# Low-level signature features stacked along the contraction dimension for a two-matmul split-precision product, with expert index loads moved into the expert helpers

A Trainium2 kernel in raw Bass, reviewed for correctness before it was run.

## The reference

~~~python
import numpy as np
import jax
import jax.numpy as jnp
def _softmax(x, axis=-1):
    return jax.nn.softmax(x, axis=axis)
def _gelu(x):
    return jax.nn.gelu(x, approximate=True)
def _silu(x):
    return jax.nn.silu(x)
def _sigmoid(x):
    return jax.nn.sigmoid(x)
def _layernorm(x, axis=-1, eps=1e-05):
    m = jnp.mean(x, axis=axis, keepdims=True)
    v = jnp.var(x, axis=axis, keepdims=True)
    return (x - m) / jnp.sqrt(v + eps)
def _scatter_add(tgt, idx, src, axis=0):
    return tgt.at[idx].add(src)
def _segment_sum(src, seg, n):
    return jax.ops.segment_sum(src, seg, n)
kernel_name = 'mk_audio_tower_d1_tok_audfeat512_r4_056e57'
def setup_inputs(seed: int=0):
    np.random.seed(seed)
    _w = jnp.asarray
    def _rec_inputs():
        import jax
        import jax.numpy as jnp
        _rk = jax.random.key(seed)
        x = -0.00190633 + 1.00279 * jax.random.normal(jax.random.fold_in(_rk, 1), (64, 64, 7), jnp.float32)
        return x
    x = _rec_inputs()
    def _L0_tok_setup():
        import jax, jax.numpy as jnp
        import numpy as np
        SIG_DEPTH = 4
        def _outer(a, b):
            return (a[:, :, None] * b[:, None, :]).reshape(a.shape[0], -1)
        key = jax.random.key(seed)
        k1, k2 = jax.random.split(key)
        B, L, Cin = (64, 64, 7)
        out_dim = 128
        C = Cin + 1
        sig_channels = sum((C ** k for k in range(1, SIG_DEPTH + 1)))
        inp = jax.random.normal(k1, (B, L, Cin), dtype=jnp.float32)
        W = jax.random.normal(k2, (out_dim, sig_channels), dtype=jnp.float32) * 0.02
        b = jnp.zeros((out_dim,), dtype=jnp.float32)
        return {'inp': inp, 'W': W, 'b': b}
    _L0_tok_all = _L0_tok_setup()
    _L0_tok_in = {k: v for k, v in _L0_tok_all.items() if k in ('W', 'b')}
    del _L0_tok_all
    def _L0_attn_setup():
        import jax, jax.numpy as jnp
        import numpy as np
        HEADS = 8
        DIM_HEAD = 64
        NEG_MAX = -jnp.finfo(jnp.float32).max
        def _sn_weight(W, u, sigma):
            v = jax.lax.stop_gradient(W @ u)
            v = v / jnp.linalg.norm(v)
            u2 = jax.lax.stop_gradient(W.T @ v)
            u2 = u2 / jnp.linalg.norm(u2)
            v = jax.lax.stop_gradient(v)
            u2 = jax.lax.stop_gradient(u2)
            sig = jnp.einsum('c,cd,d->', v, W, u2)
            return W / sig * sigma
        key = jax.random.key(seed)
        ks = jax.random.split(key, 5)
        dim, inner = (128, HEADS * DIM_HEAD)
        x = jax.random.normal(ks[0], (4, 512, dim), dtype=jnp.float32)
        w_qkv = 0.02 * jax.random.normal(ks[1], (3 * inner, dim), dtype=jnp.float32)
        u_qkv = jax.random.normal(ks[2], (dim,), dtype=jnp.float32)
        u_qkv = u_qkv / jnp.linalg.norm(u_qkv)
        w_out = 0.02 * jax.random.normal(ks[3], (dim, inner), dtype=jnp.float32)
        b_out = jnp.zeros((dim,), dtype=jnp.float32)
        u_out = jax.random.normal(ks[4], (inner,), dtype=jnp.float32)
        u_out = u_out / jnp.linalg.norm(u_out)
        sigma_qkv = jnp.array(1.0, dtype=jnp.float32)
        sigma_out = jnp.array(1.0, dtype=jnp.float32)
        temperature = jnp.log(jnp.array(DIM_HEAD ** (-0.5), dtype=jnp.float32))
        return {'x': x, 'w_qkv': w_qkv, 'u_qkv': u_qkv, 'sigma_qkv': sigma_qkv, 'w_out': w_out, 'b_out': b_out, 'u_out': u_out, 'sigma_out': sigma_out, 'temperature': temperature}
    _L0_attn_all = _L0_attn_setup()
    _L0_attn_in = {k: v for k, v in _L0_attn_all.items() if k in ('w_qkv', 'u_qkv', 'sigma_qkv', 'w_out', 'b_out', 'u_out', 'sigma_out', 'temperature')}
    del _L0_attn_all
    def _L0_ffn_setup():
        import jax, jax.numpy as jnp
        import numpy as np
        E = 8
        K = 1
        D = 128
        I = 512
        B, T = (2, 512)
        key = jax.random.key(seed)
        ks = jax.random.split(key, 7)
        s = 0.02
        x = jax.random.normal(ks[0], (B, T, D), jnp.float32)
        gate_w = jax.random.normal(ks[1], (E, D), jnp.float32) * s
        w1 = jax.random.normal(ks[2], (E, I, D), jnp.float32) * s
        w2 = jax.random.normal(ks[3], (E, D, I), jnp.float32) * s
        w3 = jax.random.normal(ks[4], (E, I, D), jnp.float32) * s
        sw1 = jax.random.normal(ks[5], (I, D), jnp.float32) * s
        sw2 = jax.random.normal(ks[6], (D, I), jnp.float32) * s
        return {'x': x, 'gate_w': gate_w, 'w1': w1, 'w2': w2, 'w3': w3, 'sw1': sw1, 'sw2': sw2}
    _L0_ffn_all = _L0_ffn_setup()
    _L0_ffn_in = {k: v for k, v in _L0_ffn_all.items() if k in ('gate_w', 'w1', 'w2', 'w3', 'sw1', 'sw2')}
    del _L0_ffn_all
    return {'x': x, 'L0_tok_W': _L0_tok_in['W'], 'L0_tok_b': _L0_tok_in['b'], 'L0_attn_w_qkv': _L0_attn_in['w_qkv'], 'L0_attn_u_qkv': _L0_attn_in['u_qkv'], 'L0_attn_sigma_qkv': _L0_attn_in['sigma_qkv'], 'L0_attn_w_out': _L0_attn_in['w_out'], 'L0_attn_b_out': _L0_attn_in['b_out'], 'L0_attn_u_out': _L0_attn_in['u_out'], 'L0_attn_sigma_out': _L0_attn_in['sigma_out'], 'L0_attn_temperature': _L0_attn_in['temperature'], 'L0_ffn_gate_w': _L0_ffn_in['gate_w'], 'L0_ffn_w1': _L0_ffn_in['w1'], 'L0_ffn_w2': _L0_ffn_in['w2'], 'L0_ffn_w3': _L0_ffn_in['w3'], 'L0_ffn_sw1': _L0_ffn_in['sw1'], 'L0_ffn_sw2': _L0_ffn_in['sw2']}
def reference(x, L0_tok_W, L0_tok_b, L0_attn_w_qkv, L0_attn_u_qkv, L0_attn_sigma_qkv, L0_attn_w_out, L0_attn_b_out, L0_attn_u_out, L0_attn_sigma_out, L0_attn_temperature, L0_ffn_gate_w, L0_ffn_w1, L0_ffn_w2, L0_ffn_w3, L0_ffn_sw1, L0_ffn_sw2):
    import jax
    import jax.numpy as jnp
    def _L0_tok_ref(inp, W, b):
        import jax, jax.numpy as jnp
        import numpy as np
        SIG_DEPTH = 4
        def _outer(a, b):
            return (a[:, :, None] * b[:, None, :]).reshape(a.shape[0], -1)
        B, L, Cin = inp.shape
        t = jnp.broadcast_to(jnp.linspace(0.0, 1.0, L, dtype=inp.dtype)[None, :, None], (B, L, 1))
        x = jnp.concatenate([t, inp], axis=-1)
        C = Cin + 1
        d = SIG_DEPTH
        dx = jnp.transpose(x[:, 1:] - x[:, :-1], (1, 0, 2))
        init = tuple((jnp.zeros((B, C ** (k + 1)), x.dtype) for k in range(d)))
        def step(levels, v):
            e = [v]
            for k in range(1, d):
                e.append(_outer(e[-1], v) / (k + 1))
            new = []
            for k in range(d):
                acc = levels[k] + e[k]
                for i in range(k):
                    acc = acc + _outer(levels[i], e[k - 1 - i])
                new.append(acc)
            sig = jnp.concatenate(new, axis=-1)
            return (tuple(new), sig)
        _, sigs = jax.lax.scan(step, init, dx)
        sigs = jnp.transpose(sigs, (1, 0, 2))
        return sigs @ W.T + b
    def _L0_attn_ref(x, w_qkv, u_qkv, sigma_qkv, w_out, b_out, u_out, sigma_out, temperature):
        import jax, jax.numpy as jnp
        import numpy as np
        HEADS = 8
        DIM_HEAD = 64
        NEG_MAX = -jnp.finfo(jnp.float32).max
        def _sn_weight(W, u, sigma):
            v = jax.lax.stop_gradient(W @ u)
            v = v / jnp.linalg.norm(v)
            u2 = jax.lax.stop_gradient(W.T @ v)
            u2 = u2 / jnp.linalg.norm(u2)
            v = jax.lax.stop_gradient(v)
            u2 = jax.lax.stop_gradient(u2)
            sig = jnp.einsum('c,cd,d->', v, W, u2)
            return W / sig * sigma
        b, n, _ = x.shape
        Wq = _sn_weight(w_qkv, u_qkv, sigma_qkv)
        qkv = x @ Wq.T
        q, k, v = jnp.split(qkv, 3, axis=-1)
        def heads(t):
            return t.reshape(b, n, HEADS, DIM_HEAD).transpose(0, 2, 1, 3)
        q, k, v = (heads(q), heads(k), heads(v))
        dots = jnp.einsum('bhid,bhjd->bhij', q, k) * jnp.exp(temperature)
        eye = jnp.eye(n, dtype=bool)
        dots = jnp.where(eye, NEG_MAX, dots)
        attn = jax.nn.softmax(dots, axis=-1)
        out = jnp.einsum('bhij,bhjd->bhid', attn, v)
        out = out.transpose(0, 2, 1, 3).reshape(b, n, HEADS * DIM_HEAD)
        Wo = _sn_weight(w_out, u_out, sigma_out)
        return out @ Wo.T + b_out
    def _L0_ffn_ref(x, gate_w, w1, w2, w3, sw1, sw2):
        import jax, jax.numpy as jnp
        import numpy as np
        E = 8
        K = 1
        D = 128
        I = 512
        B, T = (2, 512)
        xf = x.reshape(-1, D)
        logits = xf @ gate_w.T
        wts, idx = jax.lax.top_k(logits, K)
        wts = jax.nn.softmax(wts, axis=-1)
        comb = jnp.einsum('nke,nk->ne', jax.nn.one_hot(idx, E, dtype=xf.dtype), wts)
        h = jax.nn.silu(jnp.einsum('nd,eid->nei', xf, w1)) * jnp.einsum('nd,eid->nei', xf, w3)
        y = jnp.einsum('nei,edi->nd', h * comb[:, :, None], w2)
        y = y + jax.nn.gelu(xf @ sw1.T, approximate=False) @ sw2.T
        return y.reshape(x.shape)
    h = _L0_tok_ref(x, L0_tok_W, L0_tok_b)
    h = h + _L0_attn_ref(_layernorm(h, axis=-1), L0_attn_w_qkv, L0_attn_u_qkv, L0_attn_sigma_qkv, L0_attn_w_out, L0_attn_b_out, L0_attn_u_out, L0_attn_sigma_out, L0_attn_temperature)
    h = h + _L0_ffn_ref(_layernorm(h, axis=-1), L0_ffn_gate_w, L0_ffn_w1, L0_ffn_w2, L0_ffn_w3, L0_ffn_sw1, L0_ffn_sw2)
    return h
_drawn_inputs = setup_inputs
def setup_inputs(seed=0):
    import zlib
    import numpy as np
    out = dict(_drawn_inputs(seed))
    spreads = {'L0_tok_b': (0.0, 0.8), 'L0_attn_b_out': (0.0, 0.8)}
    factors = {'L0_attn_w_qkv': 4.773,
     'L0_attn_u_qkv': 8.0,
     'L0_attn_w_out': 4.83,
     'L0_attn_u_out': 8.0,
     'L0_ffn_gate_w': 8.0,
     'L0_ffn_w1': 8.0,
     'L0_ffn_w2': 8.0,
     'L0_ffn_w3': 8.0,
     'L0_ffn_sw1': 8.0,
     'L0_ffn_sw2': 8.0}
    for name, (base, spread) in spreads.items():
        noise = np.random.default_rng([zlib.crc32(name.encode()), seed]).standard_normal(out[name].shape)
        drawn = base * np.exp(spread * noise) if base else spread * noise
        out[name] = jnp.asarray(drawn.astype(out[name].dtype))
    for name, factor in factors.items():
        out[name] = (out[name] * factor).astype(out[name].dtype)
    return out
~~~

## The kernel before

This version passed the check below.

Parts that the change does not touch are left out, as marked.

~~~python
from contextlib import ExitStack
import concourse.bass as bass
from concourse import mybir
F32 = mybir.dt.float32
F32R = mybir.dt.float32r
BF16 = mybir.dt.bfloat16
I32 = mybir.dt.int32
U32 = mybir.dt.uint32
ALU = mybir.AluOpType
ACT = mybir.ActivationFunctionType
AX = mybir.AxisListType.X
P = 128
SEQS, LEN, CHANNELS = 64, 64, 8
TILES = SEQS * LEN // P
DIM = 128
HEADS, HEAD_DIM = 8, 64
PAIRS = HEADS // 2
INNER = HEADS * HEAD_DIM
EXPERTS, HIDDEN = 8, 512
HC = HIDDEN // P
SORTED = TILES + EXPERTS - 1
ROW = DIM + 1
C2 = CHANNELS * CHANNELS
C3 = C2 * CHANNELS
LOW = 1 + CHANNELS + C2
UC = C3 // P
EPS = 1e-5
NO_TOKEN = 1 << 20
GROUP = 4
GROUPS = TILES // GROUP
LAST, LAST_BUT_ONE = TILES - 1, TILES - 2
FILL = SORTED // 3
SMALL_STEPS, NORM_STEPS, ROUTE_STEPS = 19, 10, 21
SQUARED_STEP = 6
def spread(ap, axis, shape):
    return ap.unsqueeze(axis).to_broadcast(shape)
def is_tile(i, t):
    return isinstance(i, int) and i == t
def build(nc, x_next, x_prev, w_low, w_high, tok_b, wqkv, u_qkv, wout_t, wout, u_out, b_out,
          scalars, gate_t, w13_t, w2_t, sw1_t, sw2_t, square, mask_c, steps, out):
    with ExitStack() as ctx:
        def sb(name, shape, dt=F32):
            return ctx.enter_context(nc.sbuf_tensor(name, shape, dt))
        def sem(name):
            return ctx.enter_context(nc.semaphore(name))
        x2T_dram = nc.dram_tensor("x2_columns", [P, TILES * P], F32, kind="Internal").ap()
        sorted_rows = nc.dram_tensor("sorted_rows", [SORTED * P, ROW], F32, kind="Internal").ap()
        tail = sb("tail", [P, 2 * HIDDEN])[:]
        x2 = sb("x2", [P, TILES, ROW])
        h = sb("h", [P, TILES, DIM])
        w13 = sb("w13", [P, EXPERTS, 2 * HIDDEN])
        whigh = sb("whigh", [P, 2, UC, CHANNELS * DIM], F32R)
        wlow = sb("wlow", [LOW, 2, CHANNELS * DIM], F32R)
        tokb = sb("tokb", [P, DIM])
        qkw = sb("qkw", [P, HEADS, DIM])
        vow = sb("vow", [P, 2, HEADS * DIM], F32R)
        def parts(flat, *sizes):
            at = 0
            for size in sizes:
                yield flat[:, at:at + size]
                at += size
        in_c = TILES * CHANNELS
        whigh_in, wqkv_sb, wlow_in = parts(
            w13[:].rearrange("p e n -> p (e n)"), UC * CHANNELS * DIM, 3 * INNER, CHANNELS * DIM)
        whigh_in = whigh_in.rearrange("p (c n) -> p c n", c=UC)
        wqkv_sb = wqkv_sb.rearrange("p (c d) -> p c d", d=DIM)
        wlow_in = wlow_in[0:LOW, :]
        e2, xn_in, xp_in, wout_sb, sw1_in = parts(
            h[:].rearrange("p t d -> p (t d)"), TILES * C2, in_c, in_c, INNER, HIDDEN)
        wu_terms, wtwu = e2[:, 0:4 * INNER], e2[:, 2 * INNER:4 * INNER]
        e2 = e2.rearrange("p (t a) -> p t a", a=C2)
        xn_in, xp_in = (t.rearrange("p (t c) -> p t c", c=CHANNELS) for t in (xn_in, xp_in))
        fill, t3, t4, v3 = parts(x2[:].rearrange("p t r -> p (t r)"), FILL * ROW, in_c, in_c, in_c)
        fill = fill.rearrange("p (t r) -> p t r", r=ROW)
        t3, t4, v3 = (t.rearrange("p (t c) -> p t c", c=CHANNELS) for t in (t3, t4, v3))
        uq = sb("uq", [P, DIM])
        woutT = sb("woutT", [P, PAIRS, DIM])
        uo = tail[:, 0:INNER]
        bout = sb("bout", [P, DIM])
        scal = sb("scal", [P, 3])
# ... lines 81 to 83 left out
        sq = sb("sq", [P, 5, P])
        ident, before, upto, below, ones = (sq[:, n, :] for n in range(5))
        ident_b = sb("ident_b", [P, P], BF16)
        mask = sb("mask", [P, C3], BF16)
        stepc = sb("stepc", [P, EXPERTS + TILES + SORTED])
        rev_expert = stepc[:, 0:EXPERTS]
        tile_edges = stepc[:, EXPERTS:EXPERTS + TILES]
        tile_index = stepc[:, EXPERTS + TILES:]
        v = sb("v", [P, TILES, CHANNELS])
        vh = sb("vh", [P, TILES, CHANNELS])
        levels = sb("levels", [P, TILES * (LOW + C2)])
        low = levels[:, 0:TILES * LOW].rearrange("p (t a) -> p t a", a=LOW)
        g3 = levels[:, TILES * LOW:].rearrange("p (t a) -> p t a", a=C2)
        e3 = sb("e3", [P, C3])
        g4 = sb("g4", [P, C3])
        low_tile = sb("low_tile", [P, LOW])
        uth = sb("uth", [P, UC, P], F32R)
        utl = sb("utl", [P, UC, P], F32R)
        lowth = sb("lowth", [LOW, P], F32R)
        lowtl = sb("lowtl", [LOW, P], F32R)
        z = sb("z", [P, CHANNELS, DIM])
        maskf = z[:].rearrange("p c d -> p (c d)")[:, 0:C3]
        z4 = sb("z4", [P, 4, DIM])
        z1 = sb("z1", [P, DIM])
        xn = sb("xn", [P, DIM])
        xT = sb("xT", [P, P])
        xTh = sb("xTh", [P, P], F32R)
        xTl = sb("xTl", [P, P], F32R)
        xqk = sb("xqk", [P, PAIRS, 2, 2, LEN])
# ... lines 113 to 129 left out
        def taker(*hosts):
            parts = [[t, 0] for t in hosts]
            def take(*shape):
                size = 1
                for n in shape:
# ... lines 135 to 183 left out
        B = [ctx.enter_context(nc.psum_tensor(f"bank{n}", [P, 512], F32)) for n in range(8)]
# ... lines 185 to 233 left out
        def _(sp):
# ... lines 235 to 237 left out
            for c in range(UC):
                sp.dma_start(whigh_in[:, c, :], w_high[:, c, :]).then_inc(ld_sig[c], 16)
            sp.dma_start(wlow_in, w_low).then_inc(ld_sig[UC], 16)
            sp.dma_start(wqkv_sb, wqkv).then_inc(ld_w, 16)
            sp.dma_start(woutT[:], wout_t).then_inc(ld_w, 16)
# ... lines 243 to 254 left out
            for n in range(SORTED // FILL):
                sp.dma_start(sorted_rows[n * FILL * P:(n + 1) * FILL * P, :].rearrange("(t p) r -> p t r", p=P),
                             fill).then_inc(fill_sent, 16)
            sp.wait_ge(w_lo, UC - 1)
            sp.wait_ge(w_lo_pool, 2)
            sp.wait_ge(norm_mm, 1)
            sp.wait_ge(ww_psum, 4)
            sp.dma_start(w13[:], w13_t).then_inc(ld_w13, 16)
            def spill(t):
                sp.wait_ge(x2T_sb, t + 1)
                sp.dma_start(x2T_dram[:, bass.ds(t * P, P)], x2t[:]).then_inc(x2T_sent, 16)
            def load_group(g):
                sp.dma_start(xg_in[:, g % 2, :], x2T_dram[:, g * GROUP * P:(g + 1) * GROUP * P]) \
# ... lines 268 to 292 left out
            with sp.Fori(2, SORTED - 2, 2) as j:
                for k in range(2):
                    sp.wait_ge(rT_psum, j + (k - 1))
                    sp.wait_ge(id_kept, j + (k - 1))
                    sp.dma_start(rows[:, k, :], sorted_rows[bass.ds((j + k) * P, P), :]).then_inc(rows_in[k], 16)
            sp.wait_ge(rT_psum, SORTED - 2)
            sp.wait_ge(id_kept, SORTED - 2)
            sp.dma_start(rows[:, 0, :], sorted_rows[(SORTED - 1) * P:SORTED * P, :]).then_inc(rows_in[0], 16)
        @block.gpsimd
        def _(pool):
            nc.gpsimd.memset(powers[:, 0:1], -0.5).then_inc(powers_set, 1)
            nc.gpsimd.memset(powers[:, 1:2], 0.5).then_inc(powers_set, 1)
            pool.wait_ge(powers_set, 2)
            nc.gpsimd.memset(pz[:], 0.0).then_inc(pads_zeroed, 1)
            nc.gpsimd.memset(fill[:, :, 0:DIM], 0.0)
            nc.gpsimd.memset(fill[:, :, DIM:ROW].bitcast(I32), NO_TOKEN).then_inc(filled, 1)
            G = nc.gpsimd
            def level3(s, first=False):
                if not first:
                    pool.wait_ge(u4_psum, s)
                shape = [P, 1, C2, CHANNELS]
                def by3(t):
                    return t[:].rearrange("p (o a c) -> p o a c", o=1, c=CHANNELS)
                G.tensor_tensor(by3(e3), spread(low[:, bass.ds(s, 1), 1 + CHANNELS:LOW], 3, shape),
                                spread(v[:, bass.ds(s, 1), :], 2, shape), ALU.mult)
                G.tensor_tensor(by3(g4), spread(g3[:, bass.ds(s, 1), :], 3, shape),
                                spread(vh[:, bass.ds(s, 1), :], 2, shape), ALU.mult).then_inc(e3_ready, 1)
            def add_channels(s):
                pool.wait_ge(z_sb, 2 * s + 2)
# ... lines 322 to 330 left out
            def iteration(i, f, u, acc):
# ... lines 332 to 336 left out
                if u:
                    add_channels(i + 2)
            def remainder(out_, x_, hi):
                G.tensor_tensor(out_, x_, hi.bitcast(F32), ALU.subtract).then_inc(w_lo_pool, 1)
            pool.wait_ge(small, 5)
            G.tensor_tensor(g3.rearrange("p t (a c) -> p t a c", c=CHANNELS),
                            spread(t4, 3, [P, TILES, CHANNELS, CHANNELS]),
                            spread(v3, 2, [P, TILES, CHANNELS, CHANNELS]), ALU.mult).then_inc(g3_outer, 1)
            pool.wait_ge(small, 13)
            level3(0, True)
            pool.wait_ge(w_hi, UC)
            remainder(whigh[:, 1, UC - 1, :], whigh_in[:, UC - 1, :], whigh[:, 0, UC - 1, :])
            pool.wait_ge(w_hi, UC + 1)
            remainder(wlow[:, 1, :], wlow_in, wlow[:, 0, :])
            pool.wait_ge(ld_w, 32)
            pool.wait_ge(ld_sn, 64)
            pool.wait_ge(s2_psum, 4)
            G.tensor_tensor(wu_terms[:, 0:3 * INNER].rearrange("p (c d) -> p c d", d=DIM), wqkv_sb,
                            spread(uq[:], 1, [P, 3 * INNER // P, DIM]), ALU.mult)
            G.tensor_tensor(wu_terms[:, 3 * INNER:], wout_sb, uo, ALU.mult).then_inc(wu_ready, 1)
            level3(1)
            add_channels(0)
            root(0, ln1, 0)
            level3(2)
            pool.wait_ge(norm_step, SQUARED_STEP)
            G.tensor_tensor(fac[:, 2:4], fac[:, 2:4], powers[:, 1:2].to_broadcast([P, 2]), ALU.pow) \
                .then_inc(norm_root, 1)
            pool.wait_ge(small, SMALL_STEPS)
# ... lines 365 to 381 left out
            for j in range(SORTED):
                pool.wait_ge(y_done, j + 1)
                nc.gpsimd.indirect_dma_start(
                    out=out[:, :], out_offset=bass.IndirectOffsetOnAxis(ap=ids[:, j:j + 1], axis=0),
                    in_=y[:, j % 2, :], in_offset=None, bounds_check=TILES * P - 1, oob_is_err=False,
                    compute_op=ALU.add).then_inc(y_sent[j % 2], 16)
            pool.wait_ge(y_sent[0], 16 * ((SORTED + 1) // 2))
            pool.wait_ge(y_sent[1], 16 * (SORTED // 2))
        @block.scalar
        def _(a):
            A = nc.scalar
            for c in range(UC):
                a.wait_ge(ld_sig[c], 16)
                A.copy(whigh[:, 0, c, :], whigh_in[:, c, :]).then_inc(w_hi, 1)
            a.wait_ge(ld_sig[UC], 16)
            A.copy(wlow[:, 0, :], wlow_in).then_inc(w_hi, 1)
            a.wait_ge(ld_sn, 64)
            A.activation(fac[:, 0:1], scal[:, 2:3], ACT.Exp).then_inc(exp_temp, 1)
            def low_features(s, first=False):
                if not first:
                    a.wait_ge(u4_psum, s)
                A.copy(low_tile[:], low[:, bass.ds(s, 1), :].rearrange("p o a -> p (o a)")).then_inc(low_ready, 1)
            def features_hi(s):
                a.wait_ge(u4_psum, s + 1)
                A.copy(uth[:].rearrange("p c t -> p (c t)"), B[0][:]).then_inc(u4_hi, 1)
                A.copy(lowth[:], B[3][0:LOW, 0:P]).then_inc(u4_hi, 1)
            def x_hi(t):
                a.wait_ge(xT_psum, t + 1)
                A.copy(xTh[:], B[3][:, 2 * P:3 * P]).then_inc(xT_hi, 1)
                A.copy(xT[:], B[3][:, 2 * P:3 * P]).then_inc(xT_hi, 1)
            def x2_transposed(t, first=False):
                a.wait_ge(x2T_psum, t + 1)
                if not first:
                    a.wait_ge(x2T_sent, 16 * t)
                A.copy(x2t[:], B[4][:, 0:P]).then_inc(x2T_sb, 1)
            def keep_x2(t):
                a.wait_ge(x2_ready, t + 1)
                A.copy(x2[:, bass.ds(t, 1), 0:DIM].rearrange("p o d -> p (o d)"), x2n[:]).then_inc(x2_kept, 1)
            def iteration(i, f, acc, prev=True, second=False):
                for n in range(2):
# ... lines 422 to 444 left out
                a.wait_ge(p_psum, i + 1)
                A.copy(pz[0:LEN, :, :, 0, :],
                       B[6][0:LEN, :].rearrange("k (c h q) -> k c h q", c=PAIRS, h=2)).then_inc(pA_sb, 1)
                if prev:
                    x2_transposed(i - 1, second)
                if f:
                    features_hi(i + 3)
                if is_tile(i, LAST):
                    gelus(1, 1, range(1, 2))
                    a.wait_ge(up_psum, HC)
                    x_group_hi(2, 0)
            for n in range(2):
                a.wait_ge(ww_psum, n + 1)
                A.copy(qkw[:, 4 * n:4 * n + 4, :].rearrange("p h d -> p (h d)"), B[6 + n][:]).then_inc(qkw_sb, 1)
            a.wait_ge(small, 13)
            low_features(0, True)
            features_hi(0)
            low_features(1)
            features_hi(1)
            for n in range(2):
                a.wait_ge(ww_psum, n + 3)
                A.copy(vow[:, 0, n * 512:(n + 1) * 512], B[5 - n][:]).then_inc(ww_hi, 1)
            low_features(2)
            x_hi(0)
            features_hi(2)
            a.wait_ge(norm_step, NORM_STEPS)
            a.wait_ge(pads_zeroed, 1)
            a.wait_ge(small, SMALL_STEPS)
            a.wait_ge(ld_sw, 32)
            A.copy(sw1[:, 0, :], sw1_in).then_inc(sw_hi, 1)
            a.wait_ge(fill_sent, 16 * (SORTED // FILL))
            iteration(0, True, True, False)
            iteration(1, True, True, True, True)
            with a.Fori(2, TILES - 3) as i:
                iteration(i, True, True)
            iteration(TILES - 3, False, True)
            def x_group_hi(g, k):
                a.wait_ge(xg_loaded[k], (g - k) * 8 + 16)
                A.copy(xgh[k], xg_in[:, k, :]).then_inc(xg_hi, 1)
            def gelus(g, k, chunks=range(HC)):
                for c in chunks:
                    a.wait_ge(up_psum, g * HC + (c + 1))
                    A.activation(gelu[k][c], B[c][:], ACT.Gelu).then_inc(gelu_done, 1)
            a.wait_ge(y_psum, 2 * TILES)
            x_group_hi(0, 0)
            iteration(TILES - 2, False, True)
# ... lines 491 to 497 left out
            with a.Fori(2, GROUPS - 3, 2) as g:
                for k in range(2):
# ... lines 500 to 502 left out
                    for m in range(2):
                        e = (g + (k - 2)) * 2 + m
                        A.copy(w1h[:, bass.ds(e, 1), :].rearrange("p o n -> p (o n)"),
                               w13[:, bass.ds(e, 1), 0:HIDDEN].rearrange("p o n -> p (o n)")).then_inc(w1_hi, 1)
            for k in range(2):
                a.wait_ge(down_psum, GROUPS - 3 + k)
# ... lines 509 to 512 left out
            def rows_transposed(j, k):
                a.wait_ge(rT_psum, j + 1)
                nc.scalar.copy(rowsTh[:, k, :], B[7 * k][:, 0:P]).then_inc(rT_hi, 1)
                nc.scalar.copy(rowsT[:, k, :], B[7 * k][:, 0:P]).then_inc(rT_hi, 1)
            def result(j, k, reused=True):
                a.wait_ge(ed_psum, j + 1)
                if reused:
                    a.wait_ge(y_sent[k], (j - k) * 8)
                nc.scalar.copy(y[:, k, :], B[6][:, 0:DIM]).then_inc(y_done, 1)
            rows_transposed(0, 0)
            rows_transposed(1, 1)
# ... lines 524 to 538 left out
        def _(d):
            V = nc.vector
# ... lines 541 to 546 left out
            def after(n):
                d.wait_ge(small, n)
            def remainder(out_, x_, hi, done):
                return V.tensor_tensor(out_, x_, hi.bitcast(F32), ALU.subtract).then_inc(done, 1)
            def outer(out_, left, right):
# ... lines 552 to 584 left out
            for c in range(UC - 1):
                d.wait_ge(w_hi, c + 1)
                remainder(whigh[:, 1, c, :], whigh_in[:, c, :], whigh[:, 0, c, :], w_lo)
            def one(ap):
# ... lines 589 to 591 left out
            def layer_norm(n, done, t, src, dst):
# ... lines 593 to 601 left out
                return finish
            def weigh(s, half, first=False):
                cs = slice(half * 4, half * 4 + 4)
                d.wait_ge(y_psum, 2 * s + (half + 1))
                if half == 0 and not first:
                    d.wait_ge(tree, 3 * s - 2)
# ... lines 608 to 610 left out
            def tile_h(t):
                return one(h[:, bass.ds(t, 1), :])
            def first_norm(t):
                d.wait_ge(h_psum, t + 1)
# ... lines 615 to 617 left out
                layer_norm(0, ln1, t, tile_h(t), xn[:])().then_inc(xn_ready, 1)
                V.tensor_tensor(tile_h(t), tile_h(t), bout[:], ALU.add).then_inc(h_biased, 1)
            def x_lo(t):
                d.wait_ge(xT_hi, 2 * t + 2)
                remainder(xTl[:], B[3][:, 2 * P:3 * P], xTh[:], xT_lo)
            def features_lo(s):
                d.wait_ge(u4_hi, 2 * s + 2)
                remainder(utl[:].rearrange("p c t -> p (c t)"), B[0][:], uth[:].rearrange("p c t -> p (c t)"),
                          u4_lo)
                remainder(lowtl[:], B[3][0:LOW, 0:P], lowth[:], u4_lo)
            def residual(t):
                d.wait_ge(att_psum, t + 1)
                d.wait_ge(h_biased, t + 1)
                V.scalar_tensor_tensor(tile_h(t), B[7][:, 0:DIM], fac[:, 6:7], tile_h(t), ALU.mult, ALU.add) \
                    .then_inc(h2_done, 1)
            def second_norm(t, first=False):
                if not first:
                    d.wait_ge(x2_kept, t)
                    d.wait_ge(x2T_psum, t)
# ... lines 637 to 640 left out
            def keep_logits(t):
                d.wait_ge(lg_psum, t + 1)
                V.tensor_copy(one(logits[:, bass.ds(t, 1), :]), B[4][:, P:P + EXPERTS]).then_inc(lg_sb, 1)
            def x_group_lo(g, k):
                d.wait_ge(xg_hi, g + 1)
                remainder(xgl[k], xg_in[:, k, :], xgh[k], xg_lo)
            def iteration(i, f, u, acc, prev=True):
# ... lines 648 to 659 left out
                d.wait_ge(exp_done, i + 1)
                V.reduce_sum(rinv[:, 0, :], prob[:], axis=AX).then_inc(summed, 1)
                d.wait_ge(summed, 2 * i + 1)
                V.reciprocal(rinv[:, 1, :], rinv[:, 0, :]).then_inc(summed, 1)
# ... lines 664 to 686 left out
            d.wait_ge(ld_c, 80)
            V.tensor_copy(ident_b[:], ident).then_inc(consts_cast, 1)
            V.tensor_copy(mask[:], maskf).then_inc(consts_cast, 1)
            nq = 3 * INNER // P
# ... lines 691 to 805 left out
            def keep_ids(j, k):
                d.wait_ge(rows_in[k], (j - k) * 8 + 16)
                V.tensor_copy(ids[:, bass.ds(j, 1)], rows[:, k, DIM:ROW].bitcast(U32)).then_inc(id_kept, 1)
            def gate(j, k):
                d.wait_ge(silu_done, j + 1)
# ... lines 811 to 836 left out
        def _(pe):
            T = nc.tensor
            def mm(out_, lhsT, rhs, start=True, stop=True):
                return T.matmul(out_, lhsT, rhs, start=start, stop=stop)
            def col(c, n=P):
# ... lines 842 to 845 left out
            pe.wait_ge(small, 1)
            mm(B[1][:, 0:TILES * CHANNELS], before, v[:].rearrange("p t c -> p (t c)")).then_inc(s1_psum, 1)
            per = 512 // C2
            for n in range(TILES // per):
# ... lines 850 to 853 left out
            def weight_products(banks, left, right):
                for n in range(2):
                    rows_ = slice(n * HEAD_DIM, (n + 1) * HEAD_DIM)
                    for c in range(PAIRS):
                        last = mm(banks[n][:, col(c)], wqkv_sb[rows_, left + c, :], right[rows_, c, :])
                    last.then_inc(ww_psum, 1)
            def norm_columns():
                nq = 3 * INNER // P
                pe.wait_ge(norm_step, 1)
                pe.wait_ge(qkw_sb, 2)
                for c in range(nq):
                    mm(B[6][0:1, 0:DIM], wu[:, c:c + 1], wqkv_sb[:, c, :], c == 0, c == nq - 1)
                mm(B[7][0:1, :], wu[:, nq:nq + 1], wout_sb).then_inc(norm_mm, 1)
            def features(s, part, read=True):
                if part == 0:
                    pe.wait_ge(e3_ready, s + 1)
                for c in range(2 * part, 2 * part + 2):
                    T.matmul(B[0][:, col(c)], g4[:, col(c)], ident, is_transpose=True, start=True, stop=False)
                    mm(B[0][:, col(c)], e3[:, col(c)], before, False, True)
                if part == 1:
                    pe.wait_ge(low_ready, s + 1)
                    if read:
                        pe.wait_ge(xT_lo, s - 1)
                    T.transpose(B[3][0:LOW, 0:P], low_tile[:], ident).then_inc(u4_psum, 1)
            def project(s, lo, hi, first=False):
                if lo == 0:
                    if not first:
                        pe.wait_ge(z_sb, 2 * s)
                    pe.wait_ge(u4_hi, 2 * s + 2)
                    pe.wait_ge(u4_lo, 2 * s + 2)
                for n in range(lo, hi):
                    half_, c = divmod(n, UC + 1)
                    if first and half_ == 0:
                        pe.wait_ge(w_lo if c < UC - 1 else w_lo_pool, c + 1 if c < UC - 1 else c - UC + 2)
                    bank, cols = B[1 + half_][:], col(half_, 512)
                    if c < UC:
                        uh, ul, wh_, wl_ = uth[:, c, :], utl[:, c, :], whigh[:, 0, c, cols], whigh[:, 1, c, cols]
                    else:
                        uh, ul, wh_, wl_ = lowth[:], lowtl[:], wlow[:, 0, cols], wlow[:, 1, cols]
                    mm(bank, uh, wh_, c == 0, False)
                    mm(bank, uh, wl_, False, False)
                    last = mm(bank, ul, wh_, False, c == UC)
                    if c == UC:
                        last.then_inc(y_psum, 1)
            def accumulate(s):
                pe.wait_ge(tree, 3 * s + 3)
                mm(B[3][:, P:P + DIM], upto, z1[:]).then_inc(h_psum, 1)
            def x_columns(t):
                pe.wait_ge(xn_ready, t + 1)
                T.transpose(B[3][:, 2 * P:3 * P], xn[:], ident).then_inc(xT_psum, 1)
            def three(out_, lhs, rhs):
                mm(out_, lhs[0], rhs[0], True, False)
                mm(out_, lhs[0], rhs[1], False, False)
                return mm(out_, lhs[1], rhs[0], False, True)
            def x2_columns(t):
                pe.wait_ge(x2_ready, t + 1)
                T.transpose(B[4][:, 0:P], x2n[:], ident).then_inc(x2T_psum, 1)
            def router(t):
                pe.wait_ge(x2T_sb, t + 1)
                mm(B[4][:, P:P + EXPERTS], x2t[:], gateT[:]).then_inc(lg_psum, 1)
            def up(g, k, chunks=range(HC), first=False):
                pe.wait_ge(xg_lo, g + 1)
                for c in chunks:
                    if not first:
                        pe.wait_ge(gelu_done, g * HC + (c + 1 - HC))
                    three(B[c][:], [sw1[:, n, col(c)] for n in range(2)], (xgh[k], xgl[k])) \
                        .then_inc(up_psum, 1)
            def down(g, k, tiles=range(GROUP), first=False):
                pe.wait_ge(gelu_done, (g + 1) * HC)
                if not first:
# ... lines 924 to 928 left out
                if GROUP - 1 in tiles:
                    last.then_inc(down_psum, 1)
            def iteration(i, f, u, acc, prev=True):
                x = (xTh[:], xTl[:])
# ... lines 933 to 935 left out
                for hd in range(HEADS):
                    by_pair = B[5 + hd // 4][:].rearrange("p (c s h q) -> p c h s q", c=2, s=2, h=2)
                    last = mm(by_pair[:, hd // 2 % 2, hd % 2, :, :], qkw[:, place(hd), :], xT[:])
                    if hd % 4 == 3:
                        last.then_inc(g_psum, 1)
                pe.wait_ge(xT_lo, i + 1)
                if prev:
# ... lines 943 to 952 left out
                for c in range(PAIRS):
                    for s in range(2):
                        last = mm(B[4][:, col(2 * c + s, LEN)],
                                  xqk[:, c, s, :, :].rearrange("p h q -> p (h q)"),
                                  xT[:, col(s, LEN)], False, c == PAIRS - 1 and s == 1)
                last.then_inc(s_psum, 1)
                if u:
                    project(i + 2, 2, 5)
# ... lines 961 to 974 left out
                for c in range(PAIRS):
                    last = T.transpose(B[6][:, col(c)], prob[:, 2 * c:2 * c + 2, :].rearrange("p s k -> p (s k)"),
                                       ident)
                last.then_inc(p_psum, 1)
                if prev:
                    x2_columns(i - 1)
# ... lines 981 to 987 left out
                for hd in range(HEADS):
                    last = mm(B[7][:, 0:DIM], pz[:, hd // 2, hd % 2, :, :].rearrange("k s q -> k (s q)"),
                              xvo[:, place(hd), :], hd == 0, hd == HEADS - 1)
                last.then_inc(att_psum, 1)
                if prev:
                    router(i - 1)
# ... lines 994 to 1001 left out
            pe.wait_ge(small, 15)
            features(0, 1, False)
            project(0, 0, 10, True)
            features(1, 0)
            features(1, 1, False)
            pe.wait_ge(small, SMALL_STEPS)
            weight_products((B[5], B[4]), 2 * PAIRS, woutT)
            norm_columns()
            pe.wait_ge(u4_hi, 4)
            pe.wait_ge(u4_lo, 4)
            accumulate(0)
            project(1, 0, 10)
            pe.wait_ge(norm_step, 5)
            mm(B[6][:, 256:260], ones, nrm[:]).then_inc(norm_mm, 1)
            x_columns(0)
            features(2, 0)
            features(2, 1)
            pe.wait_ge(consts_cast, 2)
            pe.wait_ge(ww_lo, 2)
# ... lines 1021 to 1033 left out
            mm(B[4][:, 0:TILES * EXPERTS], below, oh[:].rearrange("p t e -> p (t e)"))
            mm(B[7][:, 0:TILES * EXPERTS], ones, oh[:].rearrange("p t e -> p (t e)")).then_inc(rank_psum, 1)
            down(1, 1, first=True)
            with pe.Fori(2, GROUPS - 3, 2) as g:
# ... lines 1038 to 1042 left out
            down(GROUPS - 2, 0)
            down(GROUPS - 1, 1)
            def expert(j):
                return pe.value_load(exp_i[0:1, bass.ds(j, 1)], min_val=0, max_val=EXPERTS - 1)
            def rows_in_columns(j, k, first=False):
                pe.wait_ge(rows_in[k], (j - k) * 8 + 16)
                if not first:
                    pe.wait_ge(rT_lo, j - 1)
                T.transpose(B[7 * k][:, 0:P], rows[:, k, 0:DIM], ident).then_inc(rT_psum, 1)
            def expert_up(j, k, e, first=False):
                if not first:
                    pe.wait_ge(hid_done, j - 1)
                pe.wait_ge(rT_hi, 2 * j + 2)
                hi, lo, w3 = (w[:, bass.ds(e, 1), cols].rearrange("p o i -> p (o i)") for w, cols in
                              ((w1h, col(0, HIDDEN)), (w1l, col(0, HIDDEN)), (w13, col(1, HIDDEN))))
                mm(B[2 + 2 * k][:], rowsT[:, k, :], w3)
                pe.wait_ge(rT_lo, j + 1)
                three(B[1 + 2 * k][:], (rowsTh[:, k, :], rowsTl[:, k, :]), (hi, lo)).then_inc(eu_psum, 1)
            def hidden_in_columns(j, k, first=False):
                pe.wait_ge(hid_done, j + 1)
                if not first:
                    pe.wait_ge(hT_sb, j)
                for c in range(HC):
                    last = T.transpose(B[5][:, col(c)], hid[:, k, col(c)], ident)
                last.then_inc(hT_psum, 1)
            def expert_down(j, k, e, first=False):
                pe.wait_ge(hT_sb, j + 1)
                if not first:
                    pe.wait_ge(y_done, j)
                for c in range(HC):
                    last = mm(B[6][:, 0:DIM], hidT[:, k, c, :],
                              w2[:, bass.ds(e, 1), c, :].rearrange("p o d -> p (o d)"), c == 0, c == HC - 1)
                last.then_inc(ed_psum, 1)
            pe.wait_ge(pos_ready, 2)
            pe.wait_ge(added, GROUPS)
            pe.wait_ge(ld_w2, 16)
            pe.wait_ge(w1_lo, EXPERTS)
            rows_in_columns(0, 0, True)
            rows_in_columns(1, 1, True)
            expert_up(0, 0, expert(0), True)
            expert_up(1, 1, expert(1), True)
            hidden_in_columns(0, 0, True)
            rows_in_columns(2, 0)
            expert_up(2, 0, expert(2))
            hidden_in_columns(1, 1)
            rows_in_columns(3, 1)
            expert_down(0, 0, expert(0), True)
            done = SORTED - 3 - (SORTED - 3 - 2) % 4
            with pe.Fori(2, done - 3, 4) as j:
                e_up = expert(j + 1)
                for n in range(4):
                    k = n % 2
                    expert_up(j + (n + 1), 1 - k, e_up)
                    hidden_in_columns(j + n, k)
                    rows_in_columns(j + (n + 2), k)
                    e_down = expert(j + (n - 1))
                    if n < 3:
                        e_up = expert(j + (n + 2))
                    expert_down(j + (n - 1), 1 - k, e_down)
            for j in range(done, SORTED + 1):
                if j + 1 < SORTED:
                    expert_up(j + 1, (j + 1) % 2, expert(j + 1))
                if j < SORTED:
                    hidden_in_columns(j, j % 2)
                if j + 2 < SORTED:
                    rows_in_columns(j + 2, j % 2)
                expert_down(j - 1, (j - 1) % 2, expert(j - 1))
_IN = ["x_next", "x_prev", "w_low", "w_high", "tok_b", "wqkv", "u_qkv", "wout_t", "wout", "u_out",
       "b_out", "scalars", "gate_t", "w13_t", "w2_t", "sw1_t", "sw2_t", "square", "mask_c", "steps"]
def kernel(x, L0_tok_W, L0_tok_b, L0_attn_w_qkv, L0_attn_u_qkv, L0_attn_sigma_qkv, L0_attn_w_out,
           L0_attn_b_out, L0_attn_u_out, L0_attn_sigma_out, L0_attn_temperature, L0_ffn_gate_w,
           L0_ffn_w1, L0_ffn_w2, L0_ffn_w3, L0_ffn_sw1, L0_ffn_sw2):
    import numpy as np
    import concourse.bacc as bacc
    from concourse.bass_utils import run_bass_kernel_spmd
    time = np.arange(LEN, dtype=np.float32) * (np.float32(1) / np.float32(LEN - 1))
    path = np.concatenate([np.broadcast_to(time[None, :, None], (SEQS, LEN, 1)), np.asarray(x)], axis=-1)
    def tokens(a):
        padded = np.zeros((SEQS, LEN, CHANNELS), np.float32)
        padded[:, :LEN - 1] = a
        return padded.reshape(TILES, P, CHANNELS).transpose(1, 0, 2)
    def on_all(a):
        a = np.asarray(a)
        return np.broadcast_to(a.reshape(1, -1), (P, a.size))
    w = np.asarray(L0_tok_W).reshape(DIM, LOW + C3, CHANNELS).transpose(1, 2, 0).reshape(LOW + C3, -1)
    w1, w2, w3 = np.asarray(L0_ffn_w1), np.asarray(L0_ffn_w2), np.asarray(L0_ffn_w3)
    wqkv, wout = np.asarray(L0_attn_w_qkv), np.asarray(L0_attn_w_out)
    n = np.arange(P)
    same = n[:, None] // LEN == n[None, :] // LEN
    key = np.arange(C3) % LEN
    masked = (key[None, :] == n[:, None] % LEN) | (key[None, :] == LEN - 1)
    arrays = {
        "x_next": tokens(path[:, 1:]),
        "x_prev": tokens(path[:, :-1]),
        "w_low": w[:LOW],
        "w_high": w[LOW:].reshape(UC, P, -1).transpose(1, 0, 2),
        "tok_b": on_all(L0_tok_b),
        "wqkv": wqkv.reshape(-1, P, DIM).transpose(1, 0, 2),
        "u_qkv": on_all(L0_attn_u_qkv),
        "wout_t": wout.T.reshape(PAIRS, P, DIM).transpose(1, 0, 2),
        "wout": wout,
        "u_out": on_all(L0_attn_u_out),
        "b_out": on_all(L0_attn_b_out),
        "scalars": np.stack([np.broadcast_to(np.asarray(s), (P,)) for s in
                             (L0_attn_sigma_qkv, L0_attn_sigma_out, L0_attn_temperature)], axis=1),
        "gate_t": np.asarray(L0_ffn_gate_w).T,
        "w13_t": np.concatenate([w1, w3], axis=1).transpose(2, 0, 1),
        "w2_t": w2.reshape(EXPERTS, DIM, HC, P).transpose(3, 0, 2, 1),
        "sw1_t": np.asarray(L0_ffn_sw1).T,
        "sw2_t": np.asarray(L0_ffn_sw2).T.reshape(HC, P, DIM).transpose(1, 0, 2),
        "square": np.stack([n[:, None] == n[None, :], same & (n[:, None] < n[None, :]),
# ... lines 1154 to 1161 left out
    args = [nc.dram_tensor(k, arrays[k].shape, F32, kind="ExternalInput").ap() for k in _IN]
    out = nc.dram_tensor("out", (TILES * P, DIM), F32, kind="ExternalOutput").ap()
# ... lines 1164 to 1167 left out
~~~

## The change

The token projection multiplies 73 low-level features by their weights as hi·hi, hi·lo and lo·hi, three matmuls per half. The change places repeated copies of the features on the partition dimension, 64 second-level features three times and nine others three times at a step of 16. Some copies become remainders in place, and the weight rows are laid out to match, so two matmuls of 128 and 105 rows give the same sum. It also moves the expert index load inside `expert_up` and `expert_down`, so the loop no longer carries indices between calls.

~~~diff
--- before.py
+++ after.py
@@ -21,9 +21,12 @@
 SORTED = TILES + EXPERTS - 1
 ROW = DIM + 1
 C2 = CHANNELS * CHANNELS
 C3 = C2 * CHANNELS
-LOW = 1 + CHANNELS + C2
+FEW = 1 + CHANNELS
+LOW = FEW + C2
+FEW_STEP = 16
+STACKED = C2 + 2 * FEW_STEP + FEW
 UC = C3 // P
 EPS = 1e-5
 NO_TOKEN = 1 << 20
 GROUP = 4
@@ -49,9 +52,9 @@
         x2 = sb("x2", [P, TILES, ROW])
         h = sb("h", [P, TILES, DIM])
         w13 = sb("w13", [P, EXPERTS, 2 * HIDDEN])
         whigh = sb("whigh", [P, 2, UC, CHANNELS * DIM], F32R)
-        wlow = sb("wlow", [LOW, 2, CHANNELS * DIM], F32R)
+        wlow = sb("wlow", [P, 2, CHANNELS * DIM], F32R)
         tokb = sb("tokb", [P, DIM])
         qkw = sb("qkw", [P, HEADS, DIM])
         vow = sb("vow", [P, 2, HEADS * DIM], F32R)
         def parts(flat, *sizes):
@@ -60,12 +63,12 @@
                 yield flat[:, at:at + size]
                 at += size
         in_c = TILES * CHANNELS
         whigh_in, wqkv_sb, wlow_in = parts(
-            w13[:].rearrange("p e n -> p (e n)"), UC * CHANNELS * DIM, 3 * INNER, CHANNELS * DIM)
+            w13[:].rearrange("p e n -> p (e n)"), UC * CHANNELS * DIM, 3 * INNER, 2 * CHANNELS * DIM)
         whigh_in = whigh_in.rearrange("p (c n) -> p c n", c=UC)
         wqkv_sb = wqkv_sb.rearrange("p (c d) -> p c d", d=DIM)
-        wlow_in = wlow_in[0:LOW, :]
+        wlow_in = wlow_in.rearrange("p (s n) -> p s n", s=2)
         e2, xn_in, xp_in, wout_sb, sw1_in = parts(
             h[:].rearrange("p t d -> p (t d)"), TILES * C2, in_c, in_c, INNER, HIDDEN)
         wu_terms, wtwu = e2[:, 0:4 * INNER], e2[:, 2 * INNER:4 * INNER]
         e2 = e2.rearrange("p (t a) -> p t a", a=C2)
@@ -95,13 +98,12 @@
         low = levels[:, 0:TILES * LOW].rearrange("p (t a) -> p t a", a=LOW)
         g3 = levels[:, TILES * LOW:].rearrange("p (t a) -> p t a", a=C2)
         e3 = sb("e3", [P, C3])
         g4 = sb("g4", [P, C3])
-        low_tile = sb("low_tile", [P, LOW])
+        low_tile = sb("low_tile", [P, 2 * P])
         uth = sb("uth", [P, UC, P], F32R)
         utl = sb("utl", [P, UC, P], F32R)
-        lowth = sb("lowth", [LOW, P], F32R)
-        lowtl = sb("lowtl", [LOW, P], F32R)
+        lowt = sb("lowt", [P, 2, P], F32R)
         z = sb("z", [P, CHANNELS, DIM])
         maskf = z[:].rearrange("p c d -> p (c d)")[:, 0:C3]
         z4 = sb("z4", [P, 4, DIM])
         z1 = sb("z1", [P, DIM])
@@ -302,8 +304,9 @@
         def _(pool):
             nc.gpsimd.memset(powers[:, 0:1], -0.5).then_inc(powers_set, 1)
             nc.gpsimd.memset(powers[:, 1:2], 0.5).then_inc(powers_set, 1)
             pool.wait_ge(powers_set, 2)
+            nc.gpsimd.memset(low_tile[:], 0.0).then_inc(pads_zeroed, 1)
             nc.gpsimd.memset(pz[:], 0.0).then_inc(pads_zeroed, 1)
             nc.gpsimd.memset(fill[:, :, 0:DIM], 0.0)
             nc.gpsimd.memset(fill[:, :, DIM:ROW].bitcast(I32), NO_TOKEN).then_inc(filled, 1)
             G = nc.gpsimd
@@ -346,9 +349,10 @@
             level3(0, True)
             pool.wait_ge(w_hi, UC)
             remainder(whigh[:, 1, UC - 1, :], whigh_in[:, UC - 1, :], whigh[:, 0, UC - 1, :])
             pool.wait_ge(w_hi, UC + 1)
-            remainder(wlow[:, 1, :], wlow_in, wlow[:, 0, :])
+            lo_rows = slice(0, C2 + FEW)
+            remainder(wlow[lo_rows, 1, :], wlow_in[lo_rows, 1, :], wlow[lo_rows, 1, :])
             pool.wait_ge(ld_w, 32)
             pool.wait_ge(ld_sn, 64)
             pool.wait_ge(s2_psum, 4)
             G.tensor_tensor(wu_terms[:, 0:3 * INNER].rearrange("p (c d) -> p c d", d=DIM), wqkv_sb,
@@ -393,19 +397,22 @@
             for c in range(UC):
                 a.wait_ge(ld_sig[c], 16)
                 A.copy(whigh[:, 0, c, :], whigh_in[:, c, :]).then_inc(w_hi, 1)
             a.wait_ge(ld_sig[UC], 16)
-            A.copy(wlow[:, 0, :], wlow_in).then_inc(w_hi, 1)
+            A.copy(wlow[:], wlow_in).then_inc(w_hi, 1)
             a.wait_ge(ld_sn, 64)
             A.activation(fac[:, 0:1], scal[:, 2:3], ACT.Exp).then_inc(exp_temp, 1)
             def low_features(s, first=False):
                 if not first:
                     a.wait_ge(u4_psum, s)
-                A.copy(low_tile[:], low[:, bass.ds(s, 1), :].rearrange("p o a -> p (o a)")).then_inc(low_ready, 1)
+                A.copy(low_tile[:, 0:3 * C2].rearrange("p (n a) -> p n a", n=3),
+                       low[:, bass.ds(s, 1), FEW:].to_broadcast([P, 3, C2])).then_inc(low_ready, 1)
+                A.copy(low_tile[:, 3 * C2:3 * C2 + 3 * FEW_STEP].rearrange("p (n a) -> p n a", n=3)[:, :, 0:FEW],
+                       low[:, bass.ds(s, 1), 0:FEW].to_broadcast([P, 3, FEW])).then_inc(low_ready, 1)
             def features_hi(s):
                 a.wait_ge(u4_psum, s + 1)
                 A.copy(uth[:].rearrange("p c t -> p (c t)"), B[0][:]).then_inc(u4_hi, 1)
-                A.copy(lowth[:], B[3][0:LOW, 0:P]).then_inc(u4_hi, 1)
+                A.copy(lowt[:], B[3][:].rearrange("p (n t) -> p n t", t=P)[:, 0:4:3, :]).then_inc(u4_hi, 1)
             def x_hi(t):
                 a.wait_ge(xT_psum, t + 1)
                 A.copy(xTh[:], B[3][:, 2 * P:3 * P]).then_inc(xT_hi, 1)
                 A.copy(xT[:], B[3][:, 2 * P:3 * P]).then_inc(xT_hi, 1)
@@ -456,8 +463,9 @@
             for n in range(2):
                 a.wait_ge(ww_psum, n + 1)
                 A.copy(qkw[:, 4 * n:4 * n + 4, :].rearrange("p h d -> p (h d)"), B[6 + n][:]).then_inc(qkw_sb, 1)
             a.wait_ge(small, 13)
+            a.wait_ge(pads_zeroed, 1)
             low_features(0, True)
             features_hi(0)
             low_features(1)
             features_hi(1)
@@ -467,9 +475,9 @@
             low_features(2)
             x_hi(0)
             features_hi(2)
             a.wait_ge(norm_step, NORM_STEPS)
-            a.wait_ge(pads_zeroed, 1)
+            a.wait_ge(pads_zeroed, 2)
             a.wait_ge(small, SMALL_STEPS)
             a.wait_ge(ld_sw, 32)
             A.copy(sw1[:, 0, :], sw1_in).then_inc(sw_hi, 1)
             a.wait_ge(fill_sent, 16 * (SORTED // FILL))
@@ -623,9 +631,12 @@
             def features_lo(s):
                 d.wait_ge(u4_hi, 2 * s + 2)
                 remainder(utl[:].rearrange("p c t -> p (c t)"), B[0][:], uth[:].rearrange("p c t -> p (c t)"),
                           u4_lo)
-                remainder(lowtl[:], B[3][0:LOW, 0:P], lowth[:], u4_lo)
+                rows_ = slice(C2, P)
+                remainder(lowt[rows_, 0, :], B[3][rows_, 0:P], lowt[rows_, 0, :], u4_lo)
+                rows_ = slice(C2 + 2 * FEW_STEP, STACKED)
+                remainder(lowt[rows_, 1, :], B[3][rows_, 3 * P:], lowt[rows_, 1, :], u4_lo)
             def residual(t):
                 d.wait_ge(att_psum, t + 1)
                 d.wait_ge(h_biased, t + 1)
                 V.scalar_tensor_tensor(tile_h(t), B[7][:, 0:DIM], fac[:, 6:7], tile_h(t), ALU.mult, ALU.add) \
@@ -870,32 +881,31 @@
                 for c in range(2 * part, 2 * part + 2):
                     T.matmul(B[0][:, col(c)], g4[:, col(c)], ident, is_transpose=True, start=True, stop=False)
                     mm(B[0][:, col(c)], e3[:, col(c)], before, False, True)
                 if part == 1:
-                    pe.wait_ge(low_ready, s + 1)
+                    pe.wait_ge(low_ready, 2 * s + 2)
                     if read:
                         pe.wait_ge(xT_lo, s - 1)
-                    T.transpose(B[3][0:LOW, 0:P], low_tile[:], ident).then_inc(u4_psum, 1)
+                    T.transpose(B[3][:, 0:P], low_tile[:, 0:P], ident)
+                    T.transpose(B[3][:, 3 * P:], low_tile[:, P:], ident).then_inc(u4_psum, 1)
             def project(s, lo, hi, first=False):
                 if lo == 0:
                     if not first:
                         pe.wait_ge(z_sb, 2 * s)
                     pe.wait_ge(u4_hi, 2 * s + 2)
-                    pe.wait_ge(u4_lo, 2 * s + 2)
+                    pe.wait_ge(u4_lo, 3 * s + 3)
                 for n in range(lo, hi):
                     half_, c = divmod(n, UC + 1)
                     if first and half_ == 0:
                         pe.wait_ge(w_lo if c < UC - 1 else w_lo_pool, c + 1 if c < UC - 1 else c - UC + 2)
                     bank, cols = B[1 + half_][:], col(half_, 512)
                     if c < UC:
-                        uh, ul, wh_, wl_ = uth[:, c, :], utl[:, c, :], whigh[:, 0, c, cols], whigh[:, 1, c, cols]
+                        mm(bank, uth[:, c, :], whigh[:, 0, c, cols], c == 0, False)
+                        mm(bank, uth[:, c, :], whigh[:, 1, c, cols], False, False)
+                        mm(bank, utl[:, c, :], whigh[:, 0, c, cols], False, False)
                     else:
-                        uh, ul, wh_, wl_ = lowth[:], lowtl[:], wlow[:, 0, cols], wlow[:, 1, cols]
-                    mm(bank, uh, wh_, c == 0, False)
-                    mm(bank, uh, wl_, False, False)
-                    last = mm(bank, ul, wh_, False, c == UC)
-                    if c == UC:
-                        last.then_inc(y_psum, 1)
+                        mm(bank, lowt[:, 0, :], wlow[:, 0, cols], False, False)
+                        mm(bank, lowt[0:STACKED, 1, :], wlow[0:STACKED, 1, cols], False, True).then_inc(y_psum, 1)
             def accumulate(s):
                 pe.wait_ge(tree, 3 * s + 3)
                 mm(B[3][:, P:P + DIM], upto, z1[:]).then_inc(h_psum, 1)
             def x_columns(t):
@@ -1007,9 +1017,9 @@
             pe.wait_ge(small, SMALL_STEPS)
             weight_products((B[5], B[4]), 2 * PAIRS, woutT)
             norm_columns()
             pe.wait_ge(u4_hi, 4)
-            pe.wait_ge(u4_lo, 4)
+            pe.wait_ge(u4_lo, 6)
             accumulate(0)
             project(1, 0, 10)
             pe.wait_ge(norm_step, 5)
             mm(B[6][:, 256:260], ones, nrm[:]).then_inc(norm_mm, 1)
@@ -1048,9 +1058,10 @@
                 pe.wait_ge(rows_in[k], (j - k) * 8 + 16)
                 if not first:
                     pe.wait_ge(rT_lo, j - 1)
                 T.transpose(B[7 * k][:, 0:P], rows[:, k, 0:DIM], ident).then_inc(rT_psum, 1)
-            def expert_up(j, k, e, first=False):
+            def expert_up(j, k, first=False):
+                e = expert(j)
                 if not first:
                     pe.wait_ge(hid_done, j - 1)
                 pe.wait_ge(rT_hi, 2 * j + 2)
                 hi, lo, w3 = (w[:, bass.ds(e, 1), cols].rearrange("p o i -> p (o i)") for w, cols in
@@ -1064,9 +1075,10 @@
                     pe.wait_ge(hT_sb, j)
                 for c in range(HC):
                     last = T.transpose(B[5][:, col(c)], hid[:, k, col(c)], ident)
                 last.then_inc(hT_psum, 1)
-            def expert_down(j, k, e, first=False):
+            def expert_down(j, k, first=False):
+                e = expert(j)
                 pe.wait_ge(hT_sb, j + 1)
                 if not first:
                     pe.wait_ge(y_done, j)
                 for c in range(HC):
@@ -1078,36 +1090,32 @@
             pe.wait_ge(ld_w2, 16)
             pe.wait_ge(w1_lo, EXPERTS)
             rows_in_columns(0, 0, True)
             rows_in_columns(1, 1, True)
-            expert_up(0, 0, expert(0), True)
-            expert_up(1, 1, expert(1), True)
+            expert_up(0, 0, True)
+            expert_up(1, 1, True)
             hidden_in_columns(0, 0, True)
             rows_in_columns(2, 0)
-            expert_up(2, 0, expert(2))
+            expert_up(2, 0)
             hidden_in_columns(1, 1)
             rows_in_columns(3, 1)
-            expert_down(0, 0, expert(0), True)
+            expert_down(0, 0, True)
             done = SORTED - 3 - (SORTED - 3 - 2) % 4
             with pe.Fori(2, done - 3, 4) as j:
-                e_up = expert(j + 1)
                 for n in range(4):
                     k = n % 2
-                    expert_up(j + (n + 1), 1 - k, e_up)
+                    expert_up(j + (n + 1), 1 - k)
                     hidden_in_columns(j + n, k)
                     rows_in_columns(j + (n + 2), k)
-                    e_down = expert(j + (n - 1))
-                    if n < 3:
-                        e_up = expert(j + (n + 2))
-                    expert_down(j + (n - 1), 1 - k, e_down)
+                    expert_down(j + (n - 1), 1 - k)
             for j in range(done, SORTED + 1):
                 if j + 1 < SORTED:
-                    expert_up(j + 1, (j + 1) % 2, expert(j + 1))
+                    expert_up(j + 1, (j + 1) % 2)
                 if j < SORTED:
                     hidden_in_columns(j, j % 2)
                 if j + 2 < SORTED:
                     rows_in_columns(j + 2, j % 2)
-                expert_down(j - 1, (j - 1) % 2, expert(j - 1))
+                expert_down(j - 1, (j - 1) % 2)
 _IN = ["x_next", "x_prev", "w_low", "w_high", "tok_b", "wqkv", "u_qkv", "wout_t", "wout", "u_out",
        "b_out", "scalars", "gate_t", "w13_t", "w2_t", "sw1_t", "sw2_t", "square", "mask_c", "steps"]
 def kernel(x, L0_tok_W, L0_tok_b, L0_attn_w_qkv, L0_attn_u_qkv, L0_attn_sigma_qkv, L0_attn_w_out,
            L0_attn_b_out, L0_attn_u_out, L0_attn_sigma_out, L0_attn_temperature, L0_ffn_gate_w,
@@ -1124,8 +1132,9 @@
     def on_all(a):
         a = np.asarray(a)
         return np.broadcast_to(a.reshape(1, -1), (P, a.size))
     w = np.asarray(L0_tok_W).reshape(DIM, LOW + C3, CHANNELS).transpose(1, 2, 0).reshape(LOW + C3, -1)
+    gap = np.zeros((FEW_STEP - FEW, w.shape[1]), np.float32)
     w1, w2, w3 = np.asarray(L0_ffn_w1), np.asarray(L0_ffn_w2), np.asarray(L0_ffn_w3)
     wqkv, wout = np.asarray(L0_attn_w_qkv), np.asarray(L0_attn_w_out)
     n = np.arange(P)
     same = n[:, None] // LEN == n[None, :] // LEN
@@ -1133,9 +1142,11 @@
     masked = (key[None, :] == n[:, None] % LEN) | (key[None, :] == LEN - 1)
     arrays = {
         "x_next": tokens(path[:, 1:]),
         "x_prev": tokens(path[:, :-1]),
-        "w_low": w[:LOW],
+        "w_low": np.stack([np.concatenate([w[FEW:LOW], w[FEW:LOW]]),
+                           np.concatenate([w[FEW:LOW], w[:FEW], gap, w[:FEW], gap, w[:FEW],
+                                           np.zeros((P - STACKED, w.shape[1]), np.float32)])], axis=1),
         "w_high": w[LOW:].reshape(UC, P, -1).transpose(1, 0, 2),
         "tok_b": on_all(L0_tok_b),
         "wqkv": wqkv.reshape(-1, P, DIM).transpose(1, 0, 2),
         "u_qkv": on_all(L0_attn_u_qkv),
~~~

## The check

The check is the build for the chip, then a run in the instruction-level simulator with its race detector on. The run must end, and the outputs must be finite and agree with the reference within bounds. The ways it can end:

A. it passes
B. a data race: two accesses to the same memory (SBUF, PSUM or DRAM) that nothing orders, a PSUM bank conflict among them
C. a semaphore race: a wait that different increments can meet, or an increment or clear that is not ordered with a wait and can change what the wait sees
D. deadlock or hang: instructions wait on each other for ever, whether the build finds the cycle, the simulator stops, or the run times out
E. NaN or inf turns up in an output or on the way
F. wrong values: finite, but they differ from the reference by more than the check allows
G. a read of memory that was never written or still holds another tile's data, or an access out of bounds
H. the build refuses the kernel: no space, an operand or instruction that the hardware rules do not allow, or a check of the builder such as low-precision accumulation
I. the chip stops the program with an error

## The review, before the run

**Layout.** `low_tile` columns 0:192 hold three copies of the 64 level-2 features. Columns 192, 208 and 224 each start a copy of the nine others.
- After the two transposes, block 0 holds level 2 on rows 0:64 and again on 64:128.
- Block 1 holds level 2 on 0:64 and the nine on 64:73, 80:89 and 96:105.
- `features_lo` turns block 0 rows 64:128 and block 1 rows 96:105 into remainders. `C2 + 2 * FEW_STEP` is 96 and `STACKED` is 105.
- Host block 1 has 64+9+7+9+7+9+23 = 128 rows. Pool turns rows 0:73 of it into weight remainders.
- Block 0 therefore gives hi·Whi and lo·Whi for level 2. Block 1 gives hi·Wlo for level 2, then hi·Wlo, hi·Whi and lo·Whi for the nine.

All six products occur exactly once. Copies of one value round alike, so each remainder matches its hi copy.

**Uninitialised bytes.** The gaps in `low_tile` come from `memset(low_tile[:], 0.0)`. ACT waits `pads_zeroed` 1 before `low_features(0)`, and PE inherits that through `low_ready`. `wlow` is written on all 128 partitions by `A.copy(wlow[:], wlow_in)`, and `lowt` is fully written by `features_hi`.

**Semaphore counts.**
- `u4_lo`: three increments per tile; waits are `3 * s + 3` and 6 after two tiles.
- `low_ready`: two per tile, wait `2 * s + 2`.
- `u4_hi`: still two. `u4_psum`: still one, on the second transpose, so both `low_tile` reads are done when ACT rewrites it.
- `w_hi` stays UC+1 and `w_lo_pool` stays 2.
- `pads_zeroed`: Pool alone increments it, in order. ACT's wait for the `pz` memset becomes 2. Later `pz` writers follow ACT's exponentials, so they are ordered too.

**`lowt` in flight.** ACT writes it after `u4_psum` s+1. DVE rewrites parts in place after `u4_hi` 2s+2, and PE reads after `u4_lo` 3s+3. The next ACT write needs the next tile's transposes, which PE issues after the previous `project`, just as for `uth`.

**Bank 3.** Columns 384:512 are new for the features. Of the visible users, features take 0:128, h takes 128:256 and xT takes 256:384; `up` and `expert_up` later take the whole bank. `accumulate(0)` follows the `u4_hi` 4 and `u4_lo` 6 waits. Later tiles rely on `project(i + 2, 0, …)` waiting for all three remainders. `features` still waits `xT_lo`. Each features, h and xT group in this bank is one matmul, so a start flag clearing the bank's bits loses no sum of theirs.

**Accumulation flags.** Start is set only at c == 0. Stop and the `y_psum` increment sit on the last stacked matmul.

**Operand rules.** DVE starts at partition 64 with 64 rows and at 96 with 9. Each remainder has one PSUM and one SBUF input at the same start partition. The Trainium skill's VectorE page places its hang in instructions with two SBUF inputs starting in different quadrants, which these are not. `[:, 0:4:3, :]` picks blocks 0 and 3, matching `[P, 2, P]`.

**Space.** `w13` staging needs 4096+1536+2048 = 7680 of 8192 elements. `low_tile` grows by 732 bytes per partition. `lowt` equals the two old tiles, and `wlow` already reserved its bytes on every partition. The visible tensors come to roughly 173 KB, against about 208 KiB usable by the skill's SBUF page.

**Staging reuse.** The load of `w13` waits `w_lo_pool` 2, which follows ACT's `w_hi` and Pool's read of `wlow_in`.

**Expert indices.** `expert_up(j + (n + 1))` loads the same index that `e_up` carried, and `expert_down` likewise. Every load comes after `pos_ready` 2, so `exp_i` is complete.

**Least trust.** The lines left out deserve it: a wait there on `low_ready` or `u4_lo` still using old counts would release early, for example one guarding reuse of `levels`. Every visible wait on them was rescaled. SBUF headroom and the uneven stepped slice come next.

A 87%, B 4%, C 1%, D 1%, E 0.5%, F 2%, G 1%, H 3%, I 0.5%

Forecast: A

## The result

The version passed the check.

## Why

One passing run of the changed version is shown, and the version before it also passed. No run with a part left out is shown, so the slips named below are not run.

**The algebra.** Three products are needed per feature group.
- Block 0 has level 2 on rows 0:64 and 64:128, both against the high weights. `rows_ = slice(C2, P)` makes the second copy a remainder. That gives hi·Whi and lo·Whi.
- Block 1 has level 2 on rows 0:64 against weight remainders, which gives hi·Wlo.
- Block 1 also has the nine features on rows 64:73, 80:89 and 96:105. `lo_rows = slice(0, C2 + FEW)` ends at 73, so only the first of these meets weight remainders. `slice(C2 + 2 * FEW_STEP, STACKED)` is 96:105, so only the last holds feature remainders.

Each of the six products occurs once. An end of 64 for `lo_rows` would have left the nine features' hi·Whi in twice and their hi·Wlo out.

**Gaps.** `nc.gpsimd.memset(low_tile[:], 0.0)` fills the columns that no copy writes. ACT waits on `pads_zeroed` 1 before its first copy into `low_tile`, and PE waits on ACT's `low_ready`. Without the memset, the transposes would read memory that the simulator fills with NaN. The weight gaps are zero on the host and reach `wlow` through `A.copy(wlow[:], wlow_in)`. Those rows add zero times zero.

**Counts that grew.** `features_lo` now increments `u4_lo` three times per tile.
- `project` waits `3 * s + 3`. For tile 0 the old `2 * s + 2` is 2. That can be met before the last remainder, while rows 96:105 still hold the high parts.
- The prologue waits 6 before `accumulate(0)`. The old 4 is met after tile 1's first remainder. Unless the `tree` wait inside `accumulate`, whose other side lies in lines left out, already orders it, PE could then write bank 3 while DVE still reads columns 0:128 or 384:512 of it, which is a bank conflict.
- `low_ready` rises twice per tile and PE waits `2 * s + 2`. For tile 0 the old `s + 1` is 1, which could let the second transpose read the nine features' columns before they are copied.

`u4_psum` still rises once, on the second transpose. PE runs in order, so that increment covers both reads of `low_tile`. On the first transpose it would have released ACT too early.

**`pads_zeroed`.** Pool sets `low_tile` first and `pz` second. The later ACT wait rose to 2, which keeps its old meaning. At 1 it would no longer have covered `pz`.

**In-place remainders.** ACT writes `lowt` after the transposes. DVE overwrites part of it after `u4_hi` reaches `2 * s + 2`, and PE reads it after `u4_lo`. The weight side runs the same way: ACT raises `w_hi` to UC+1, Pool subtracts, and PE's first `project` waits `w_lo_pool` 2.

**Space.** The staging in `w13` needs 4096 + 1536 + 2048 = 7680 of 8192 elements. The load of `w13` waits `w_lo_pool` 2, which follows both reads of `wlow_in`.

**Expert indices.** `expert_up(j)` and `expert_down(j)` load index j themselves. These are the indices the old calls passed, and all loads follow `pos_ready` 2.

**Not settled.** The steady-state placement of `features`, `project` and `low_features` on ACT and PE lies partly in lines left out. That those trips order correctly is shown by the pass, not by the text.

## On a chip

No run on a chip is shown. The simulator pass leaves open how the silicon rounds float32r in the hi and remainder split, and whether the new use of bank 3 stays free of collisions under real timing. The Trainium skill's PSUM page says such a collision ends the run with an error status and can corrupt data, and the evidence against one is the visible waits and the simulator run, whose race detector reported none.

## The review in hindsight

The forecast was right. Two steps decided it: mapping every partition row of both blocks to one of the six products, and recounting each semaphore whose increments per tile changed ("three increments per tile; waits are `3 * s + 3` and 6 after two tiles").

It also noticed that `u4_psum` stays at one increment on the second transpose, and that `pads_zeroed` now carries two meanings separated by count.

The sentence that `lowt` is protected "just as for `uth`" leans on loop lines left out, and so does the ordering of later `pz` writers after ACT's exponentials. The review did name the left-out lines as the place of least trust. Nothing in it is shown to be wrong.

## What to carry to other kernels

When a helper starts to increment a semaphore a different number of times per trip, list every wait on it, prologue constants included, and recompute each one with real numbers. When copies are stacked along the contraction dimension, write out a table of rows that pairs each operand block with its weight block, and check that every product occurs once. Rows that pad the stack and enter the matmul must be written on both sides, with zero on at least one and finite values on the other, because zero times an unwritten value need not be zero.
